# A change to a kernel

A Trainium2 kernel in raw Bass. Each change is traced through the code before it is run; then its result is given, and at the end why.

## The inputs

From the reference program:

~~~python
kernel_name = 'mk_pixart_seq_d1_seqx_r2_222b25'
~~~

The reference program's inputs, by name, type and shape:

~~~text
x: float32 [16, 256, 512]
cond_1024: float32 [16, 512]
ctx_1024: float32 [16, 256, 512]
L0_xcond_ln1_w: float32 [1024, 512]
L0_xcond_ln1_b: float32 [1024]
L0_xcond_ln2_w: float32 [1024, 512]
L0_xcond_ln2_b: float32 [1024]
L0_xcond_ln3_w: float32 [1024, 512]
L0_xcond_ln3_b: float32 [1024]
L0_xcond_qkv_w: float32 [1536, 512]
L0_xcond_sa_out_w: float32 [512, 512]
L0_xcond_q_w: float32 [512, 512]
L0_xcond_k_w: float32 [512, 512]
L0_xcond_v_w: float32 [512, 512]
L0_xcond_ca_out_w: float32 [512, 512]
L0_xcond_ffn_w1: float32 [2048, 512]
L0_xcond_ffn_b1: float32 [2048]
L0_xcond_ffn_w2: float32 [512, 2048]
L0_xcond_ffn_b2: float32 [512]
~~~

## The kernel

This version passes the check below. Parts that the changes do not touch are left out, as marked.

~~~python
from contextlib import ExitStack
import concourse.bass as bass
import numpy as np
from concourse import mybir
F32 = mybir.dt.float32
F32R = mybir.dt.float32r
ACT = mybir.ActivationFunctionType
ALU = mybir.AluOpType
AX = mybir.AxisListType
P = 128
EPS = 1e-5
ROPE_BASE = 10000.0
MATS = "qkvo"
KC = 4
T = 2
LAG = 13
WARM_START, WARM_X = 14, 14
LOW = 5
EARLY = 8
BY_ACT = 2
NE = 3
def stage_order(B):
    N = 2 * B
    places = {}
    def put(place, *step):
        places.setdefault(place, []).append(step)
    def weight_rows(place, rows, gap, lead):
        for n, row in enumerate(rows):
            put(place + gap * n - lead, "w_load", *row)
            put(place + gap * n, "w_high", *row)
            put(place + gap * n + LOW, "w_low", *row)
    def layer_rows(layer, m):
        return [(layer, m, c) for c in range(KC)]
    def spread(first, count, units):
        last = {}
        for n, unit in enumerate(units):
            place = first + n * count // len(units)
            put(place, *unit)
            last[unit[:4]] = place
        return last
    def project(m, i, t):
        return [("project", m, i, t, c) for c in range(KC)]
    def turns(last):
        for step, place in last.items():
            put(place + 5, "rope_high", *step[1:])
            put(place + 7, "rope_low", *step[1:])
            put(place + 7, "spill", *step[1:])
    def shares(*stretches):
        last = {}
        for first, count, units in stretches:
            last.update(spread(first, count, units))
        return last
# ... lines 53 to 114 left out
        if i == N - 2:
            weight_rows(p + 2, [("ffn", k, 0) for k in (4, 0, 2, 5, 6, 7, 1, 3)], 6, 15)
    for G in range(2 * N):
        turn = 32 if G < 2 * B else 30
        for n, kind in ((24, "log"), (25, "max_split"), (turn, "max_turn"), (turn + 1, "max_copy"), (turn + 2, "max_rows")):
            put(24 * G + n, kind, G)
    for quad in range(2, 4 * N):
        put(12 * quad - 20, "stack", "k", quad)
        put(12 * quad - 17, "stack", "q", quad)
    for G in range(2 * N):
        place = 3 * (8 * G + LAG + 8) + 2
        for n, kind in enumerate(("mix", "o_split", "o_low")):
            put(place + n, kind, G)
    rows = {m: layer_rows(0, m) for m in MATS}
    yield ("warm", WARM_START)
    yield ("ones",)
    for h in range(2):
        yield ("mod_load", 0, h, None)
        if h == 0:
# ... lines 134 to 143 left out
    def split(m, cs):
        for c in cs:
            yield ("w_high", *rows[m][c])
            yield ("w_low", *rows[m][c])
    def rotated(m, t):
        for kind in ("rope_high", "rope_low", "spill"):
            yield (kind, m, 0, t)
# ... lines 151 to 168 left out
    yield from (step for step in early if step[0] == "stats")
    for c in range(KC - 1):
        yield ("w_high", *rows["v"][c])
    yield from project("k", 0, 0)
    yield from (step for step in early if step[0] == "norm")
    yield from rotated("k", 0)
    yield ("w_high", *rows["v"][KC - 1])
    yield from project("q", 0, 0)
    yield from (step for step in early if step[0] == "scale")
    yield from rotated("q", 0)
    yield ("stack", "k", 0)
    for c in range(2):
        yield ("w_low", *rows["v"][c])
    yield from project("k", 0, 1)
    yield ("stack", "q", 0)
    yield from rotated("k", 1)
    for c in range(2, KC):
        yield ("w_low", *rows["v"][c])
    x_turns = [step for step in early if step[0] in turns_of_x]
    yield from project("q", 0, 1)
# ... lines 189 to 197 left out
    HEADS = 16 * N
# ... lines 199 to 212 left out
def block_kernel(nc, x, condT, ctxT, lnT, lnb, attnT, w1T, b1, w2T, b2, cos, sin, pick, ident_in, x1, x2, out):
    B, L, D = x.shape
    H = 2 * pick.shape[1]
    HD = D // H
    HALF = HD // 2
    F = b1.shape[1] * P
    HG = H // 2
    FC = F // P
    ROWS = 3 * HD
    OH = 4
    MROWS = ROWS + 2
    N_ITEMS = 2 * B
    order = list(stage_order(B))
    kinds = {}
    nth = {}
    for step in order:
        kinds[step[0]] = kinds.get(step[0], 0) + 1
        nth[step] = kinds[step[0]]
    products, raw_turn = {}, {}
    for step in order:
# ... lines 233 to 244 left out
    NW = 4
    slot_loads, turn = [0] * NW, 0
    for step in order:
# ... lines 248 to 257 left out
    for step in order:
        if step in raw_turn:
# ... lines 260 to 263 left out
    for step in order:
# ... lines 265 to 269 left out
    NB = 3
    score_users = [step for step in order if step[0] in ("scores", "weigh", "max_turn", "mix")]
    score_turn = {step: n for n, step in enumerate(score_users)}
    NS = 5
    with ExitStack() as whole:
        turned = {m: nc.dram_tensor(f"{m}_turned", (2, D, 2, L), F32, kind="Internal").ap() for m in "qk"}
        def sem(name):
            return whole.enter_context(nc.semaphore(name))
        def keep(name, shape, dt=F32):
            return whole.enter_context(nc.sbuf_tensor(name, shape, dt))
        ident = keep("ident", [P, P])
# ... lines 281 to 288 left out
        def early_hidden(c):
            return v_kept[c // 2][:, c % 2, :]
        def hidden_row(k):
            c = k // 2
            if k % 2 == 0:
                return w1T[:, c * P:(c + 1) * P].rearrange("(k p) f -> p k f", p=P)
            return w2T[c * P:(c + 1) * P, :]
        def hidden_view(k, raw):
            return raw.rearrange("p (k f) -> p k f", k=KC) if k % 2 == 0 else raw
        w_split = sem("w_split")
        with ExitStack() as stage:
            def sb(name, shape, dt=F32):
                return stage.enter_context(nc.sbuf_tensor(name, shape, dt))
# ... lines 302 to 315 left out
            NT = 2
            rot_hi, rot_lo = (sb(f"rot_{part}", [P, NT, 2, L], F32R) for part in ("hi", "lo"))
            NQ = 6
            qT = sb("qT", [MROWS, NQ, OH, L], F32R)
            kT = sb("kT", [MROWS, NQ, OH, L], F32R)
            NV = 3
            v_sb = [sb(f"v_sb{n}", [P, T, D]) if n == (N_ITEMS - 1) % NV else v_kept[(N_ITEMS - 2 - n) % NV == 0] for n in range(NV)]
            neg_max = [sb(f"neg_max{n}", [P, T, HG]) for n in range(2)]
            total = [sb(f"total{n}", [P, T, HG]) for n in range(2)]
            log_sb = sb("log_sb", [P, T, HG])
            shift = sb("shift", [P, T, HG])
            max_parts = sb("max_parts", [P, T, ROWS])
            max_rows = [sb(f"max_rows{n}", [2 * HG, L], F32R) for n in range(2)]
            NP = 9
            prob = sb("prob", [P, NP, T, L])
            o_hi = sb("o_hi", [P, KC, L], F32R)
            o_lo = sb("o_lo", [P, KC, L], F32R)
            def psum(name, n):
                return stage.enter_context(nc.psum_tensor(name, [P, n, 512], F32))
# ... lines 335 to 339 left out
            first_q = [v_sb[1 + c // 2][:, c % 2, :] for c in range(KC)]
            first_q_in = [sem(f"first_q_in{c}") for c in range(KC)]
            mod_parts = [prob_row[:, 2 * KC * D:(2 * KC + 1) * D], w_raw[:, 0, :], w_raw[:, 0, :]]
            small_in = {name: sem(f"{name}_in") for name in ("cond", "lnb", "ident", "cos", "sin")}
            x_in, res_in, ctx_in = (sem(n) for n in ("x_in", "res_in", "ctx_in"))
            raw_in = [sem(f"raw_in{n}") for n in range(NW)]
            spilled = {m: [sem(f"spilled_{m}{t}") for t in range(T)] for m in "qk"}
            stack_in = {m: [sem(f"stack_{m}{n}") for n in range(4)] for m in "qk"}
            max_rows_in = [sem(f"max_rows_in{n}") for n in range(2)]
            STACKS = {"q": 2, "k": 3}
            mod_done, mod_turned, x_turned, product_done, scores_done, max_turned, weigh_done, mix_done, rows_used = (
                sem(n) for n in ("mod_done", "mod_turned", "x_turned", "product_done", "scores_done",
                                 "max_turned", "weigh_done", "mix_done", "rows_used"))
            mod_copied = sem("mod_copied")
            w_hi_done, x_full, x_hi_done, ctx_hi_done, rot_hi_done, v_done, maxes_copied, exp_done, total_done, log_done, o_hi_done = (
                sem(n) for n in ("w_hi_done", "x_full", "x_hi_done", "ctx_hi_done", "rot_hi_done", "v_done",
                                 "maxes_copied", "exp_done", "total_done", "log_done", "o_hi_done"))
            parts_cleared = sem("parts_cleared")
            cond_padded = sem("cond_padded")
            early_done, early_kept = sem("early_done"), sem("early_kept")
            constants_set, ones_set, mod_summed, mod_added, norm_stats, norm_means, norm_var, x_normed, x_low_done, ctx_low_done = (
                sem(n) for n in ("constants_set", "ones_set", "mod_summed", "mod_added", "norm_stats", "norm_means", "norm_var",
                                 "x_normed", "x_low_done", "ctx_low_done"))
            cos_done, rope_taken, max_done, shift_done, max_hi_done, max_split, o_lo_done, res_added = (
                sem(n) for n in ("cos_done", "rope_taken", "max_done", "shift_done", "max_hi_done",
                                 "max_split", "o_lo_done", "res_added"))
            rstd_done, rope_added, rot_lo_done = (sem(n) for n in ("rstd_done", "rope_added", "rot_lo_done"))
            def by_halves(w, row, m):
                if m not in ("q", "k"):
                    return w[:, row, :]
                return w[:, row, :].rearrange("p (s h d) -> p h s d", s=2, d=HALF)
            def bank(step):
                return bank_turn[step] % NB
            def bank_left(step):
                n = bank_turn[step] - NB
                if n < 0:
                    return None
                old = bank_users[n]
                if old[0] == "project":
                    m, i, t = old[1:4]
                    if m == "v":
                        return v_done, values[i, t]
                    if m == "o":
                        return res_added, sums[i, t]
                    return rope_taken, ropes[m, i, t]
                if old[0] == "turn_x":
                    return x_full, nth[old]
                if old[0] == "mod":
                    return mod_copied, nth[old]
                if old[0] == "early":
                    return early_kept, nth[old]
                return mod_summed, nth[old]
            def score_bank(step):
                return score_turn[step] % NS
            def scores_left(step):
                n = score_turn[step] - NS
                if n < 0:
                    return None
                old = score_users[n]
                return {"scores": total_done, "weigh": exp_done, "max_turn": maxes_copied, "mix": o_lo_done}[old[0]], nth[old]
            def sides(m, i):
                if m == "o":
                    return o_hi, o_lo
                if i < B and i % 2 == 0 or B <= i < N_ITEMS and m in "kv" or i == N_ITEMS + 1:
                    return ctx_hi, ctx_lo
                return x_hi, x_lo
            def x_users(i):
                before = i - 2 if i < B or i > N_ITEMS else i - 1
                readers = "qkv" if before < B else "q" if i <= N_ITEMS else "kv"
                return max(products[m, before, t] for m in readers for t in range(T))
            def raw_row(layer, m, c):
                if (layer, m) == (0, "q"):
                    return first_q[c], first_q_in[c], 16
                slot, loads = raw_turn["w_load", layer, m, c]
                return w_raw[:, slot, :], raw_in[slot], 16 * loads
            def raw_left(step):
                old = raw_before[step]
                if old is None:
                    return None
                if old[0] == "w_load":
                    return w_split, nth["w_low", *old[1:]]
                return mod_turned, nth["mod_turn", *old[1:3]]
            def x_ready(m, i, c):
                if m == "o":
                    return o_lo_done, 2 * i + c // 2 + 1
                half = c // 2
                if m in "kv" and i >= B:
                    return ctx_low_done, 2 * (i - B) + half + 1
                return x_low_done, nth["x_low", i, half]
            def last_use(m, layer, c):
                return nth["project", m, layer * B + B - 1, 1, c]
            def rot_free(n):
                m, i, t = list(ropes)[n - 1 - NT]
                return spilled[m][t], 32 * (i + 1)
            def attention_tensor(eng):
                for step in order:
                    kind = step[0]
                    if step in bank_turn:
                        if left := bank_left(step):
                            eng.wait_ge(*left)
                    if step in score_turn:
                        if left := scores_left(step):
                            eng.wait_ge(*left)
                    if kind == "warm":
                        eng.wait_ge(parts_cleared, 1)
                        for _ in range(step[1]):
                            eng.matmul(ps_s[0:ROWS, 0, 0:ROWS], max_parts[:, 0, 0:ROWS], max_parts[:, 1, 0:ROWS], start=True, stop=True)
                    elif kind == "mod":
                        n, h = step[1:]
                        if n == 0 and h == 0:
                            eng.wait_ge(small_in["cond"], 16)
                            eng.wait_ge(cond_padded, 1)
                        for c in range(KC):
                            if n:
                                slot, loads = raw_turn["mod_load", n, h, c]
                                eng.wait_ge(raw_in[slot], 16 * loads)
                                row = w_raw[:, slot, :]
                            else:
# ... lines 458 to 516 left out
                    elif kind == "max_turn":
                        G = step[1]
                        eng.wait_ge(max_split, G + 1)
                        for t in range(T):
                            ins = eng.transpose(ps_s[0:2 * HG, score_bank(step), t * P:(t + 1) * P],
                                                max_parts[:, t, 0:2 * HG], ident[:, :])
                        ins.then_inc(max_turned, 1)
                    elif kind == "weigh":
                        n = step[1]
                        quad, j = divmod(n, OH)
                        if n % HG == 0:
                            G = n // HG
                            eng.wait_ge(max_rows_in[G % 2], 16 * (G // 2 + 1))
                        if n == 0:
                            eng.wait_ge(ones_set, 1)
                        for t in range(T):
                            ins = eng.matmul(ps_s[:, score_bank(step), t * L:(t + 1) * L], kT[:, quad % NQ, j, t * P:(t + 1) * P],
                                             qT[:, quad % NQ, j, :], start=True, stop=True)
                        ins.then_inc(weigh_done, 1)
                    elif kind == "mix":
                        G = step[1]
                        i, g = divmod(G, 2)
                        b = score_bank(step)
                        if g == 0:
                            eng.wait_ge(v_done, values[i, 1])
                        for c in (2 * g, 2 * g + 1):
                            eng.wait_ge(exp_done, OH * (KC * i + c + 1))
                            cols = slice((c % 2) * L, (c % 2 + 1) * L)
                            for k in range(T):
# ... lines 546 to 548 left out
                                                     v_sb[i % NV][:, k, c * P + j * HD:c * P + (j + 1) * HD],
                                                     prob[:, n % NP, k, :], start=k == 0, stop=k == T - 1)
                            ins.then_inc(mix_done, 1)
            def attention_scalar(eng):
                eng.preload_act_table_set("natural_log_exp_and_others")
                eng.dma_start(ident[:, :], ident_in).then_inc(small_in["ident"], 16)
                eng.dma_start(ln_b[:, :, :], lnb).then_inc(small_in["lnb"], 16)
                for step in order:
                    kind = step[0]
                    if kind == "w_high":
# ... lines 559 to 568 left out
                        if layer == "ffn":
                            eng.wait_ge(product_done, products[MATS[m // KC], 2 * B - 1, 1])
                        eng.activation(by_halves(w_hi, row, m), raw, ACT.Copy).then_inc(w_hi_done, 1)
                    elif kind == "mod_copy":
                        n, h = step[1:]
                        eng.wait_ge(mod_done, nth[step])
                        if h:
                            eng.wait_ge(mod_turned, nth[step] - 1)
                        eng.activation(mod_parts[n], ps_g[:, bank(("mod", n, h)), :], ACT.Copy).then_inc(mod_copied, 1)
                        if n == 0 and h == 0:
                            eng.dma_start(cos_sb[:, :], cos).then_inc(small_in["cos"], 16)
# ... lines 580 to 595 left out
                    elif kind == "x_high":
                        i, half = step[1:]
                        eng.wait_ge(x_full, nth[step])
                        if i >= 2 and half == 0:
                            eng.wait_ge(product_done, x_users(i))
                        ks = slice(2 * half, 2 * half + 2)
                        eng.activation(sides("q", i)[0][:, ks, :], xT[:, ks, :], ACT.Copy).then_inc(x_hi_done, 1)
                    elif kind == "ctx_split":
                        i = step[1]
# ... lines 605 to 607 left out
                        for half in range(2):
                            ks = slice(2 * half, 2 * half + 2)
                            eng.activation(ctx_hi[:, ks, :], xT[:, ks, :], ACT.Copy).then_inc(ctx_hi_done, 1)
                    elif kind == "rope_high":
                        n = ropes[step[1:]]
                        eng.wait_ge(rope_added, n)
                        if n > NT:
                            eng.wait_ge(*rot_free(n))
                        eng.activation(rot_hi[:, n % NT, :, :], rope_c[n % 2][:, :, :], ACT.Copy).then_inc(rot_hi_done, 1)
                    elif kind == "max_copy":
                        G = step[1]
                        eng.wait_ge(max_turned, G + 1)
                        if G >= 2:
                            eng.wait_ge(max_rows_in[G % 2], 16 * (G // 2))
                        eng.activation(max_rows[G % 2][:, :], ps_s[0:2 * HG, score_bank(("max_turn", G)), 0:L],
                                       ACT.Copy).then_inc(maxes_copied, 1)
                    elif kind == "max_rows":
                        G = step[1]
                        eng.wait_ge(maxes_copied, G + 1)
                        if G >= NQ // 2:
                            eng.wait_ge(weigh_done, HG * (G - NQ // 2 + 1))
                        first = 2 * G % NQ
                        into = qT[ROWS:MROWS, first:first + 2, :, :]
                        eng.dma_start(into.rearrange("p g h l -> p (g h) l").bitcast(F32),
                                      max_rows[G % 2][:, :].bitcast(F32)).then_inc(max_rows_in[G % 2], 16)
                    elif kind == "total":
                        n = step[1]
                        G, j = divmod(n, HG)
                        eng.wait_ge(max_done, n + 1)
                        if j == 0 and G >= 2:
                            eng.wait_ge(log_done, G - 1)
                        scores = ps_s[:, score_bank(("scores", n)), :]
                        for t in range(T):
                            ins = eng.activation(scores[:, t * L:(t + 1) * L], scores[:, t * L:(t + 1) * L], ACT.Exp,
                                                 bias=neg_max[G % 2][:, t, j:j + 1], accum_out=total[G % 2][:, t, j:j + 1])
                        ins.then_inc(total_done, 1)
                    elif kind == "log":
                        G = step[1]
                        eng.wait_ge(total_done, HG * (G + 1))
                        if G:
                            eng.wait_ge(shift_done, G)
                        eng.activation(log_sb[:, :, :], total[G % 2][:, :, :], ACT.Ln).then_inc(log_done, 1)
                    elif kind == "weigh":
                        n = step[1]
                        eng.wait_ge(weigh_done, n + 1)
                        if n >= NP:
                            eng.wait_ge(mix_done, (n - NP) // OH + 1)
                        eng.activation(prob[:, n % NP, :, :].rearrange("p t l -> p (t l)"), ps_s[:, score_bank(step), :],
                                       ACT.Exp).then_inc(exp_done, 1)
                    elif kind == "o_split":
                        G = step[1]
# ... lines 659 to 662 left out
                        eng.activation(o_hi[:, 2 * g:2 * g + 2, :], ps_s[:, score_bank(("mix", G)), :].rearrange("p (c l) -> p c l", l=L),
                                       ACT.Copy).then_inc(o_hi_done, 1)
                eng.preload_act_table_set("gelu_and_others")
            def attention_vector(eng):
                eng.memset(max_parts[:, :, 0:ROWS], 0.0).then_inc(parts_cleared, 1)
                eng.memset(neg_half[:, :], -0.5).then_inc(constants_set, 1)
                eng.memset(cond_sb[:, KC * B:(KC + 1) * B], 0.0).then_inc(cond_padded, 1)
                for step in order:
                    kind = step[0]
                    if kind == "stats":
                        i, t = step[1:]
                        eng.wait_ge(x_in, 16 * (i + 1))
                        if i:
                            eng.wait_ge(norm_means, T * i)
                        eng.bn_stats(stats[:, t, :], xn[:, t, :]).then_inc(norm_stats, 1)
                    elif kind == "norm":
                        i = step[1]
                        eng.wait_ge(norm_stats, T * (i + 1))
                        if i:
                            eng.wait_ge(x_normed, T * i)
                        for t in range(T):
                            eng.bn_aggr(mv[:, t, :], stats[:, t, :]).then_inc(norm_means, 1)
                        eng.wait_ge(norm_means, T * (i + 1))
                        if i:
                            eng.wait_ge(rstd_done, i)
                        eng.tensor_scalar(rstd_in[:, :], mv[:, :, 1], EPS, None, ALU.add).then_inc(norm_var, 1)
                    elif kind == "scale":
                        i, t = step[1:]
                        eng.wait_ge(rstd_done, i + 1)
                        eng.tensor_scalar(xn[:, t, :], xn[:, t, :], mv[:, t, 0:1], rstd[:, t:t + 1],
                                          ALU.subtract, ALU.mult).then_inc(x_normed, 1)
                    elif kind == "mod_add":
                        n, h = step[1:]
                        if n == 0 and h == 0:
                            eng.wait_ge(small_in["lnb"], 16)
                        eng.wait_ge(mod_turned, nth[step])
                        mine = gb[:, n, h * KC:(h + 1) * KC, :]
                        of_chunk = ps_g[:, bank(("mod_turn", n, h)), :].rearrange("p (k c b) -> p k b c", c=KC, b=2 * B)
                        before = ln_b[:, n, h * KC:(h + 1) * KC].unsqueeze(2).broadcast_to([P, KC, B])
                        eng.tensor_reduce(mine, of_chunk[:, :, 0:B, :], AX.X, ALU.add).then_inc(mod_summed, 1)
                        eng.wait_ge(mod_summed, nth[step])
                        if h == 0:
                            eng.scalar_tensor_tensor(mine, mine, 1.0, before, ALU.add, ALU.add).then_inc(mod_added, 1)
                        else:
                            eng.tensor_tensor(mine, mine, before, ALU.add).then_inc(mod_added, 1)
                    elif kind == "w_low":
                        layer, m, c = step[1:]
                        raw = raw_row(layer, m, c)[0]
                        row = m if layer == "ffn" else MATS.index(m) * KC + c
                        eng.wait_ge(w_hi_done, nth["w_high", layer, m, c])
                        eng.tensor_tensor(by_halves(w_lo, row, m), raw, by_halves(w_hi, row, m).bitcast(F32),
                                          ALU.subtract).then_inc(w_split, 1)
                    elif kind == "ones":
                        eng.memset(kT[ROWS:MROWS, :, :, :].bitcast(F32), 1.0).then_inc(ones_set, 1)
                    elif kind == "project" and step[1] in "qk" and step[4] == KC - 1:
                        m, i, t = step[1:4]
                        n = ropes[m, i, t]
                        b = bank(("project", m, i, t, 0))
                        if n == 1:
                            eng.wait_ge(small_in["cos"], 16)
                            eng.wait_ge(small_in["sin"], 16)
                        eng.wait_ge(product_done, products[m, i, t])
                        if n > 2:
# ... lines 726 to 750 left out
                    elif kind == "scores":
# ... lines 752 to 754 left out
                        if j == 0 and G >= 2:
                            eng.wait_ge(max_split, G - 1)
                        eng.tensor_reduce(neg_max[G % 2][:, :, j], ps_s[:, score_bank(step), :].rearrange("p (t l) -> p t l", l=L),
                                          AX.X, ALU.max, negate=True).then_inc(max_done, 1)
                    elif kind == "max_split":
                        G = step[1]
                        eng.wait_ge(max_done, HG * (G + 1))
                        if G:
                            eng.wait_ge(max_turned, G)
                        eng.wait_ge(log_done, G + 1)
                        eng.tensor_tensor(shift[:, :, :], neg_max[G % 2][:, :, :], log_sb[:, :, :], ALU.subtract).then_inc(shift_done, 1)
                        eng.wait_ge(shift_done, G + 1)
                        eng.tensor_reduce(max_parts[:, :, 0:HG].bitcast(F32R), shift[:, :, :].unsqueeze(3), AX.X,
                                          ALU.max).then_inc(max_hi_done, 1)
                        eng.wait_ge(max_hi_done, G + 1)
                        eng.tensor_tensor(max_parts[:, :, HG:2 * HG], shift[:, :, :], max_parts[:, :, 0:HG],
                                          ALU.subtract).then_inc(max_split, 1)
                    elif kind == "o_low":
                        G = step[1]
                        eng.wait_ge(o_hi_done, G + 1)
                        chunks = slice(2 * (G % 2), 2 * (G % 2) + 2)
                        eng.tensor_tensor(o_lo[:, chunks, :], ps_s[:, score_bank(("mix", G)), :].rearrange("p (c l) -> p c l", l=L),
                                          o_hi[:, chunks, :].bitcast(F32), ALU.subtract).then_inc(o_lo_done, 1)
                    elif kind == "x_low" and step[1] == 1:
                        i, half = step[1:]
                        ks = slice(2 * half, 2 * half + 2)
                        eng.wait_ge(x_hi_done, nth["turn_x", i, half])
                        hi, lo = sides("q", i)
                        eng.tensor_tensor(lo[:, ks, :], xT[:, ks, :], hi[:, ks, :].bitcast(F32), ALU.subtract).then_inc(x_low_done, 1)
                    elif kind == "turn_x" and step[1] >= BY_ACT:
                        i, half = step[1:]
                        layer, b = divmod(i, B)
                        if half == 0:
                            eng.wait_ge(mod_added, nth["mod_add", layer, 1])
                            if i < B or i >= N_ITEMS:
                                eng.wait_ge(x_low_done, nth["x_low", i - 1, 1])
                            else:
                                eng.wait_ge(ctx_low_done, 2 * (i - B + 1))
# ... lines 793 to 835 left out
                def load_x(i):
                    layer, b = divmod(i, B)
                    if i:
                        eng.wait_ge(x_turned, nth["turn_x", i - 1, 1])
                    if layer:
                        eng.wait_ge(x_out, 16 * (i - B + 1))
                    eng.dma_start(xn[:, :, :], (x, x1, x2)[layer][b].rearrange("(t p) d -> p t d", p=P)).then_inc(x_in, 16)
# ... lines 843 to 926 left out
        with ExitStack() as stage:
            def sb(name, shape, dt=F32):
                return stage.enter_context(nc.sbuf_tensor(name, shape, dt))
            U = 4 * P
            UT = U // P
            NU = B * L // U
            PER = U // L
            PAIRS = FC // 2
            W_PLACE = {1: 0, 2: 1, 4: 2, 5: 3, 6: 4, 7: 5, 3: 6}
            X_PLACE = {n: n - 1 for n in range(1, 8)}
            PRODUCTS = ((1, 2, 5, 6), (7,), (4, 3))
            BANK = {5: 1, 3: 1, 2: 2}
            OPENS = (1, 5, 2)
            X_ORDER = (1, 2, 3, 7, 5, 6, 4)
            NX = len(X_ORDER)
            WF = 2 * P
            cw_hi, cw_lo = ([sb(f"cw_{part}{n}", [P, 7 * WF], F32R) for n in range(2)] for part in ("hi", "lo"))
            s_sb = sb("s_sb", [P, 4, WF])
            NR = 4
# ... lines 946 to 956 left out
            def factors(part, kept):
                return [[kept[:, n // 2, 2 * (n % 2):2 * (n % 2) + 2, :] if s == 0 and n < 4 else sb(f"xf_{part}{s}{n}", [P, 2, L], F32R)
                         for n in range(7)] for s in range(2)]
            xf_hi, xf_lo = factors("hi", xx_hi), factors("lo", xx_lo)
            NH = 3
# ... lines 962 to 965 left out
            ps_y = stage.enter_context(nc.psum_tensor("ps_y", [P, UT, 512], F32))
            ps_h = stage.enter_context(nc.psum_tensor("ps_h", [P, 4, 512], F32))
# ... lines 968 to 977 left out
            def down_row(c):
                return 2 * c + 1 if 2 * c + 1 < EARLY else c + EARLY // 2 if c + EARLY // 2 < 4 * KC else 2 * (c + EARLY // 2 - 4 * KC)
            def up_place(c):
                n = c - EARLY // 2
                return divmod(n, 3) if n < 6 else (1, n - 6) if n < 9 else (0, n - 9)
            def up_row(c):
                if 2 * c < EARLY:
                    return w_hi[:, 2 * c, :], w_lo[:, 2 * c, :]
                buffer, n = up_place(c)
                cols = slice(n * D, (n + 1) * D)
                return cw_hi[buffer][:, cols], cw_lo[buffer][:, cols]
            def row_of(k):
                if k % 2 == 0:
                    return up_row(k // 2)
                return w_hi[:, down_row(k // 2), :], w_lo[:, down_row(k // 2), :]
            def factor_buffer(p):
                return (p + 1) % 2
            def pair_raw(p, n):
                return 2 * FC - EARLY + 2 * p + n
            def hidden_order():
                ahead = EARLY
                def next_x(u, first):
                    if u == NU:
                        return []
                    halves = [(j, half) for j in range(PER) for half in range(2)]
                    steps = [(place, ("norm", u, j)) for j, place in enumerate((2, 6))]
                    steps += [(place, ("scale", u, j)) for j, place in enumerate((3, 7))]
                    steps += [(place, ("turn", u, *jh)) for jh, place in zip(halves, (4, 5, 8, 9))]
                    steps += [(place, ("factor_low", u, n)) for n, place in enumerate((8, 9, 11, 12, 13, 14, 15))]
                    steps += [(place, ("factor", u, n)) for n, place in enumerate((6, 7, 10, 11, 12, 13, 14))]
                    if first == 0:
                        steps = [(place + (place < 10) - (step[0].startswith("factor") and step[2] == NX - 1), step) for place, step in steps]
                    return steps
# ... lines 1011 to 1048 left out
            def bank(p, n):
                return BANK[n] if n in BANK else 3 * (p % 2)
            def ups(p, n):
                return FC - NE + 7 * p + n
            def chunk_up(c):
                return c - NE + 1
            def gelus(a):
                if a < FC:
                    return a + 1
                p, n = divmod(a - FC, 2)
                return FC + 3 * p + 2 + n
            def downs(a):
                u, c = divmod(a, FC)
                if c == FC - 1:
                    return y_done, UT * (u + 1)
                return down_done, a + 1 - u
            def turned(u, j, half):
                return 2 * (PER * (u - 1) + j) + half + 1
# ... lines 1067 to 1144 left out
            def weights_free(p):
                return ups(p - 2, 7) if p >= 2 else chunk_up(FC - 1) if p else chunk_up(FC - 4)
            def split_free(k):
                if k % 2 == 0:
                    c = k // 2
                    return max((chunk_up(old) for old in range(EARLY // 2, c) if up_place(old) == up_place(c)), default=0)
                row = down_row(k // 2)
                return chunk_up(row // 2) if NE <= row // 2 < EARLY // 2 else 0
            def hidden_scalar(eng):
                def round_hidden(a):
                    if a >= NH:
                        eng.wait_ge(*downs(a - NH))
                    eng.activation(h_hi[a % NH][:, :], h_sb[a % 2][:, :], ACT.Copy).then_inc(h_hi_done, 1)
                def copy_sum(p, n):
                    eng.wait_ge(up_done, ups(p, (1, 4, 5)[n]))
                    eng.activation(u_sb[n][:, :], ps_h[:, bank(p, 1), 0:L], ACT.Copy).then_inc(u_copied, 1)
                def second_chunk(p):
                    a = FC + 2 * p + 1
                    c = a % FC
                    eng.wait_ge(c_done, 3 * p + 3)
                    eng.activation(h_sb[1][:, :], h_sb[1][:, :], ACT.Gelu, bias=b1_sb[:, c:c + 1]).then_inc(gelu_done, 1)
                    eng.wait_ge(gelu_done, gelus(a))
                    round_hidden(a)
# ... lines 1168 to 1239 left out
            def factor_of(n):
                return (xb[0][0], xb[0][1], xb[1][1], t_sb, xb[1][0], t_sb, xb[0][1])[n]
            def factor_ready(u, n):
                if n < 3:
                    return fx_full, turned(u, *((0, 0), (0, 1), (1, 1))[n])
                return t_done, 4 * (u - 1) + n - 2
            def hidden_vector(eng):
                eng.memset(half_sb[:, :], -0.5).then_inc(half_set, 1)
                def rest_of_hidden(a):
                    eng.wait_ge(h_hi_done, a + 1)
                    eng.tensor_tensor(h_lo[a % NH][:, :], h_sb[a % 2][:, :], h_hi[a % NH][:, :].bitcast(F32),
                                      ALU.subtract).then_inc(h_lo_done, 1)
# ... lines 1252 to 1323 left out
                def residual(u, j):
                    eng.wait_ge(fres_in[j], 16 * (u + 1))
                    for t in range(j * T, (j + 1) * T):
                        eng.tensor_tensor(f_res[t], f_res[t], b2_sb[:, :], ALU.add).then_inc(b2_added, 1)
# ... lines 1328 to 1370 left out
                def load_residual(u):
                    if u in (0, NU - 1):
                        eng.wait_ge(x_out, 16 * N_ITEMS)
                    for j in range(PER):
                        into = res if j == 0 else f_more
                        if u == 0 and j:
                            eng.wait_ge(gelu_done, NE)
                        eng.dma_start(into[:, :, :], x2[u * PER + j].rearrange("(t p) d -> p t d", p=P)).then_inc(fres_in[j], 16)
                def load_x(u, j):
                    n = PER * (u - 1) + j
                    if n:
                        eng.wait_ge(fx_turned, 2 * n)
                    else:
                        eng.wait_ge(gelu_done, 2)
                    if u == NU - 1:
                        eng.wait_ge(x_out, 16 * N_ITEMS)
                    eng.dma_start(xn[:, :, :], x2[u * PER + j].rearrange("(t p) d -> p t d", p=P)).then_inc(fx_in, 16)
                def load_row(n):
                    k = n + EARLY if n < 2 * FC - EARLY else 2 * ((n - (2 * FC - EARLY)) % FC ^ 1)
                    if n >= NR:
                        old = n - NR
                        if old < 2 * FC - EARLY:
                            eng.wait_ge(f_split, old + 1)
                        else:
                            eng.wait_ge(cw_lo_done, 3 * ((old - (2 * FC - EARLY)) // 2 + 1))
                    eng.dma_start(hidden_view(k, raw[n % NR][:, :]), hidden_row(k)).then_inc(fraw_in[n % NR], 16)
# ... lines 1397 to 1434 left out
def rope_tables(length, half):
    inv_freq = (1.0 / np.float32(ROPE_BASE) ** (np.arange(half, dtype=np.float32) / np.float32(half))).astype(np.float32)
    ang = np.arange(length, dtype=np.float32)[None, :] * np.tile(inv_freq, P // half)[:, None]
    by = (2 * half) ** -0.25
    return (np.cos(ang) * by).astype(np.float32), (np.sin(ang) * by).astype(np.float32)
def kernel(x, cond_1024, ctx_1024, L0_xcond_ln1_w, L0_xcond_ln1_b, L0_xcond_ln2_w, L0_xcond_ln2_b,
# ... lines 1441 to 1445 left out
    B, L, D = a["x"].shape
    half = 16
    cos, sin = rope_tables(L, half)
# ... lines 1449 to 1453 left out
    arrays = {
# ... lines 1455 to 1466 left out
        "pick": np.tile(np.eye(D // (2 * half) // 2, dtype=np.float32), (2, 1)),
# ... lines 1468 to 1471 left out
    ins = [nc.dram_tensor(f"in_{n}", v.shape, mybir.dt.from_np(v.dtype), kind="ExternalInput").ap() for n, v in arrays.items()]
    x1, x2 = (nc.dram_tensor(n, (B, L, D), F32, kind="Internal").ap() for n in ("x_after_self", "x_after_cross"))
    out = nc.dram_tensor("out_y", (B, L, D), F32, kind="ExternalOutput").ap()
# ... lines 1475 to 1478 left out
~~~

## The check

Each version is built for the chip and then run in the instruction-level simulator with its race detector on. The run must end, and the outputs must be finite and agree with the reference within bounds. A version can fail by a data race, a semaphore race, a deadlock, NaN or inf, wrong values, a read of memory that it has not written, or a refusal by the build. The simulator fills memory that was never written with NaN and refuses most reads of bytes that still belong to an earlier tile.

## Change 1, to the kernel above

~~~diff
--- before.py
+++ after.py
@@ -115,8 +115,7 @@
         if i == N - 2:
             weight_rows(p + 2, [("ffn", k, 0) for k in (4, 0, 2, 5, 6, 7, 1, 3)], 6, 15)
     for G in range(2 * N):
-        turn = 32 if G < 2 * B else 30
-        for n, kind in ((24, "log"), (25, "max_split"), (turn, "max_turn"), (turn + 1, "max_copy"), (turn + 2, "max_rows")):
+        for n, kind in ((24, "log"), (25, "max_split"), (32, "max_turn"), (33, "max_copy")):
             put(24 * G + n, kind, G)
     for quad in range(2, 4 * N):
         put(12 * quad - 20, "stack", "k", quad)
@@ -127,7 +126,6 @@
             put(place + n, kind, G)
     rows = {m: layer_rows(0, m) for m in MATS}
     yield ("warm", WARM_START)
-    yield ("ones",)
     for h in range(2):
         yield ("mod_load", 0, h, None)
         if h == 0:
@@ -172,16 +170,22 @@
     yield from project("k", 0, 0)
     yield from (step for step in early if step[0] == "norm")
     yield from rotated("k", 0)
+    for slot in range(2):
+        yield ("select", slot)
     yield ("w_high", *rows["v"][KC - 1])
     yield from project("q", 0, 0)
     yield from (step for step in early if step[0] == "scale")
     yield from rotated("q", 0)
+    for slot in range(2, 4):
+        yield ("select", slot)
     yield ("stack", "k", 0)
     for c in range(2):
         yield ("w_low", *rows["v"][c])
     yield from project("k", 0, 1)
     yield ("stack", "q", 0)
     yield from rotated("k", 1)
+    for slot in range(4, 6):
+        yield ("select", slot)
     for c in range(2, KC):
         yield ("w_low", *rows["v"][c])
     x_turns = [step for step in early if step[0] in turns_of_x]
@@ -220,7 +224,7 @@
     FC = F // P
     ROWS = 3 * HD
     OH = 4
-    MROWS = ROWS + 2
+    MROWS = ROWS + 2 * HG
     N_ITEMS = 2 * B
     order = list(stage_order(B))
     kinds = {}
@@ -324,8 +328,8 @@
             total = [sb(f"total{n}", [P, T, HG]) for n in range(2)]
             log_sb = sb("log_sb", [P, T, HG])
             shift = sb("shift", [P, T, HG])
-            max_parts = sb("max_parts", [P, T, ROWS])
-            max_rows = [sb(f"max_rows{n}", [2 * HG, L], F32R) for n in range(2)]
+            max_parts = sb("max_parts", [P, T, MROWS])
+            select = sb("select", [P, HG])
             NP = 9
             prob = sb("prob", [P, NP, T, L])
             o_hi = sb("o_hi", [P, KC, L], F32R)
@@ -340,25 +344,25 @@
             first_q = [v_sb[1 + c // 2][:, c % 2, :] for c in range(KC)]
             first_q_in = [sem(f"first_q_in{c}") for c in range(KC)]
             mod_parts = [prob_row[:, 2 * KC * D:(2 * KC + 1) * D], w_raw[:, 0, :], w_raw[:, 0, :]]
-            small_in = {name: sem(f"{name}_in") for name in ("cond", "lnb", "ident", "cos", "sin")}
+            small_in = {name: sem(f"{name}_in") for name in ("cond", "lnb", "ident", "cos", "sin", "select")}
             x_in, res_in, ctx_in = (sem(n) for n in ("x_in", "res_in", "ctx_in"))
             raw_in = [sem(f"raw_in{n}") for n in range(NW)]
             spilled = {m: [sem(f"spilled_{m}{t}") for t in range(T)] for m in "qk"}
             stack_in = {m: [sem(f"stack_{m}{n}") for n in range(4)] for m in "qk"}
-            max_rows_in = [sem(f"max_rows_in{n}") for n in range(2)]
+            rows_placed = [sem(f"rows_placed_by_{by}") for by in ("scalar", "vector")]
             STACKS = {"q": 2, "k": 3}
             mod_done, mod_turned, x_turned, product_done, scores_done, max_turned, weigh_done, mix_done, rows_used = (
                 sem(n) for n in ("mod_done", "mod_turned", "x_turned", "product_done", "scores_done",
                                  "max_turned", "weigh_done", "mix_done", "rows_used"))
             mod_copied = sem("mod_copied")
-            w_hi_done, x_full, x_hi_done, ctx_hi_done, rot_hi_done, v_done, maxes_copied, exp_done, total_done, log_done, o_hi_done = (
+            w_hi_done, x_full, x_hi_done, ctx_hi_done, rot_hi_done, v_done, exp_done, total_done, log_done, o_hi_done = (
                 sem(n) for n in ("w_hi_done", "x_full", "x_hi_done", "ctx_hi_done", "rot_hi_done", "v_done",
-                                 "maxes_copied", "exp_done", "total_done", "log_done", "o_hi_done"))
+                                 "exp_done", "total_done", "log_done", "o_hi_done"))
             parts_cleared = sem("parts_cleared")
             cond_padded = sem("cond_padded")
             early_done, early_kept = sem("early_done"), sem("early_kept")
-            constants_set, ones_set, mod_summed, mod_added, norm_stats, norm_means, norm_var, x_normed, x_low_done, ctx_low_done = (
-                sem(n) for n in ("constants_set", "ones_set", "mod_summed", "mod_added", "norm_stats", "norm_means", "norm_var",
+            constants_set, select_set, mod_summed, mod_added, norm_stats, norm_means, norm_var, x_normed, x_low_done, ctx_low_done = (
+                sem(n) for n in ("constants_set", "select_set", "mod_summed", "mod_added", "norm_stats", "norm_means", "norm_var",
                                  "x_normed", "x_low_done", "ctx_low_done"))
             cos_done, rope_taken, max_done, shift_done, max_hi_done, max_split, o_lo_done, res_added = (
                 sem(n) for n in ("cos_done", "rope_taken", "max_done", "shift_done", "max_hi_done",
@@ -394,9 +398,10 @@
             def scores_left(step):
                 n = score_turn[step] - NS
                 if n < 0:
-                    return None
+                    return []
                 old = score_users[n]
-                return {"scores": total_done, "weigh": exp_done, "max_turn": maxes_copied, "mix": o_lo_done}[old[0]], nth[old]
+                done = {"scores": (total_done,), "weigh": (exp_done,), "max_turn": rows_placed, "mix": (o_lo_done,)}[old[0]]
+                return [(by, nth[old]) for by in done]
             def sides(m, i):
                 if m == "o":
                     return o_hi, o_lo
@@ -438,7 +443,7 @@
                         if left := bank_left(step):
                             eng.wait_ge(*left)
                     if step in score_turn:
-                        if left := scores_left(step):
+                        for left in scores_left(step):
                             eng.wait_ge(*left)
                     if kind == "warm":
                         eng.wait_ge(parts_cleared, 1)
@@ -518,17 +523,18 @@
                         G = step[1]
                         eng.wait_ge(max_split, G + 1)
                         for t in range(T):
-                            ins = eng.transpose(ps_s[0:2 * HG, score_bank(step), t * P:(t + 1) * P],
-                                                max_parts[:, t, 0:2 * HG], ident[:, :])
+                            ins = eng.transpose(ps_s[0:MROWS, score_bank(step), t * P:(t + 1) * P],
+                                                max_parts[:, t, :], ident[:, :])
                         ins.then_inc(max_turned, 1)
                     elif kind == "weigh":
                         n = step[1]
                         quad, j = divmod(n, OH)
                         if n % HG == 0:
                             G = n // HG
-                            eng.wait_ge(max_rows_in[G % 2], 16 * (G // 2 + 1))
+                            for placed in rows_placed:
+                                eng.wait_ge(placed, G + 1)
                         if n == 0:
-                            eng.wait_ge(ones_set, 1)
+                            eng.wait_ge(select_set, NQ)
                         for t in range(T):
                             ins = eng.matmul(ps_s[:, score_bank(step), t * L:(t + 1) * L], kT[:, quad % NQ, j, t * P:(t + 1) * P],
                                              qT[:, quad % NQ, j, :], start=True, stop=True)
@@ -549,9 +555,20 @@
                                                      v_sb[i % NV][:, k, c * P + j * HD:c * P + (j + 1) * HD],
                                                      prob[:, n % NP, k, :], start=k == 0, stop=k == T - 1)
                             ins.then_inc(mix_done, 1)
+            def place_rows(eng, G, n):
+                eng.wait_ge(max_turned, G + 1)
+                if G >= NQ // 2:
+                    eng.wait_ge(weigh_done, HG * (G - NQ // 2 + 1))
+                into = qT[ROWS:MROWS, (2 * G + n) % NQ, :, :]
+                rows = ps_s[ROWS:MROWS, score_bank(("max_turn", G)), 0:L].unsqueeze(1).broadcast_to([2 * HG, OH, L])
+                if n == 0:
+                    eng.activation(into, rows, ACT.Copy).then_inc(rows_placed[0], 1)
+                else:
+                    eng.tensor_copy(into, rows).then_inc(rows_placed[1], 1)
             def attention_scalar(eng):
                 eng.preload_act_table_set("natural_log_exp_and_others")
                 eng.dma_start(ident[:, :], ident_in).then_inc(small_in["ident"], 16)
+                eng.dma_start(select[ROWS:MROWS, :], pick).then_inc(small_in["select"], 16)
                 eng.dma_start(ln_b[:, :, :], lnb).then_inc(small_in["lnb"], 16)
                 for step in order:
                     kind = step[0]
@@ -616,20 +633,14 @@
                         eng.activation(rot_hi[:, n % NT, :, :], rope_c[n % 2][:, :, :], ACT.Copy).then_inc(rot_hi_done, 1)
                     elif kind == "max_copy":
                         G = step[1]
-                        eng.wait_ge(max_turned, G + 1)
-                        if G >= 2:
-                            eng.wait_ge(max_rows_in[G % 2], 16 * (G // 2))
-                        eng.activation(max_rows[G % 2][:, :], ps_s[0:2 * HG, score_bank(("max_turn", G)), 0:L],
-                                       ACT.Copy).then_inc(maxes_copied, 1)
-                    elif kind == "max_rows":
-                        G = step[1]
-                        eng.wait_ge(maxes_copied, G + 1)
-                        if G >= NQ // 2:
-                            eng.wait_ge(weigh_done, HG * (G - NQ // 2 + 1))
-                        first = 2 * G % NQ
-                        into = qT[ROWS:MROWS, first:first + 2, :, :]
-                        eng.dma_start(into.rearrange("p g h l -> p (g h) l").bitcast(F32),
-                                      max_rows[G % 2][:, :].bitcast(F32)).then_inc(max_rows_in[G % 2], 16)
+                        place_rows(eng, G, 0)
+                    elif kind == "select":
+                        slot = step[1]
+                        if slot == 0:
+                            eng.wait_ge(small_in["select"], 16)
+                        first = slot % 2 * OH
+                        eng.activation(kT[ROWS:MROWS, slot, :, :], select[ROWS:MROWS, first:first + OH].unsqueeze(2).broadcast_to([2 * HG, OH, L]),
+                                       ACT.Copy).then_inc(select_set, 1)
                     elif kind == "total":
                         n = step[1]
                         G, j = divmod(n, HG)
@@ -664,7 +675,7 @@
                                        ACT.Copy).then_inc(o_hi_done, 1)
                 eng.preload_act_table_set("gelu_and_others")
             def attention_vector(eng):
-                eng.memset(max_parts[:, :, 0:ROWS], 0.0).then_inc(parts_cleared, 1)
+                eng.memset(max_parts[:, :, :], 0.0).then_inc(parts_cleared, 1)
                 eng.memset(neg_half[:, :], -0.5).then_inc(constants_set, 1)
                 eng.memset(cond_sb[:, KC * B:(KC + 1) * B], 0.0).then_inc(cond_padded, 1)
                 for step in order:
@@ -712,8 +723,8 @@
                         eng.wait_ge(w_hi_done, nth["w_high", layer, m, c])
                         eng.tensor_tensor(by_halves(w_lo, row, m), raw, by_halves(w_hi, row, m).bitcast(F32),
                                           ALU.subtract).then_inc(w_split, 1)
-                    elif kind == "ones":
-                        eng.memset(kT[ROWS:MROWS, :, :, :].bitcast(F32), 1.0).then_inc(ones_set, 1)
+                    elif kind == "max_copy":
+                        place_rows(eng, step[1], 1)
                     elif kind == "project" and step[1] in "qk" and step[4] == KC - 1:
                         m, i, t = step[1:4]
                         n = ropes[m, i, t]
@@ -764,10 +775,10 @@
                         eng.wait_ge(log_done, G + 1)
                         eng.tensor_tensor(shift[:, :, :], neg_max[G % 2][:, :, :], log_sb[:, :, :], ALU.subtract).then_inc(shift_done, 1)
                         eng.wait_ge(shift_done, G + 1)
-                        eng.tensor_reduce(max_parts[:, :, 0:HG].bitcast(F32R), shift[:, :, :].unsqueeze(3), AX.X,
+                        eng.tensor_reduce(max_parts[:, :, ROWS:ROWS + HG].bitcast(F32R), shift[:, :, :].unsqueeze(3), AX.X,
                                           ALU.max).then_inc(max_hi_done, 1)
                         eng.wait_ge(max_hi_done, G + 1)
-                        eng.tensor_tensor(max_parts[:, :, HG:2 * HG], shift[:, :, :], max_parts[:, :, 0:HG],
+                        eng.tensor_tensor(max_parts[:, :, ROWS + HG:MROWS], shift[:, :, :], max_parts[:, :, ROWS:ROWS + HG],
                                           ALU.subtract).then_inc(max_split, 1)
                     elif kind == "o_low":
                         G = step[1]
~~~

### Trace

1. The diff in order.
 - `stage_order`: the turn moves to place 32 for every G, `max_copy` to 33. The `max_rows` and `ones` steps go. Six `("select", slot)` steps enter the prologue.
 - `MROWS = ROWS + 2 * HG` changes the height of `qT` and `kT`.
 - `max_parts` widens to MROWS columns. `max_rows` goes and `select` [P, HG] comes.
 - Semaphores: `max_rows_in`, `maxes_copied` and `ones_set` go. `rows_placed` (two), `select_set` and `small_in["select"]` come.
 - `scores_left` returns a list.
 - `max_turn` transposes all MROWS columns. `weigh` waits on both `rows_placed` and on `select_set`.
 - `place_rows` runs on the scalar and vector engines. Scalar gains the `select` load and copies.
 - The vector memset covers all of `max_parts`, and the split is written at columns ROWS onward.

2. Sizes. `half = 16` gives HD 32. KC 4 chunks of 128 give D 512, so `pick` is eye(8) tiled twice, [16, 8]. H is 16, HG 8, ROWS 96, MROWS 112. T 2 gives L 256. Partitions 96 to 111 hold the new rows, starting at a quadrant boundary. Two `max_rows` buffers of 1024 bytes per partition go, while `max_parts` grows by 2*16*4 = 128 bytes and `select` costs 32. Space shrinks.

3. Arithmetic. Before, K rows 96 and 97 were ones and Q rows 96 and 97 were one head's high and low shift. Now `kT[96 + r, slot, j, :]` is `pick[r, slot % 2 * 4 + j]`, and `qT[96 + r, slot, j, :]` is transposed row r for every j. The product over r picks r = h and r = h + 8 with h = 4*(slot % 2) + j. Columns 96 to 103 of `max_parts` are the high parts and 104 to 111 the low parts, so the sum is high plus low of head h. Does slot parity match the quad? `quad % NQ` with NQ 6 keeps parity, and n = 4*quad + j gives n % 8 = 4*(quad % 2) + j. The head index agrees for n = 0 (slot 0, head 0), n = 30 (quad 7, slot 1, head 6) and later trips.

4. Never-written bytes. The transpose reads `max_parts[:, t, :]`, all 112 columns. `eng.memset(max_parts[:, :, :], 0.0)` covers columns 0 to 95; the reduce and the subtract cover 96 to 111. The tensor queue waits `parts_cleared` in `warm` and `max_split` at each turn. Output rows 0 to 95 are zero and unread. `warm` still reads only columns below 96, all cleared. Every byte has a writer.

5. K selection rows. The scalar queue starts `eng.dma_start(select[ROWS:MROWS, :], pick)`, and slot 0 waits `small_in["select"]` at 16, the full count. Six activations then write slots 0 to 5, each adding one to `select_set`; the first `weigh` waits for `NQ` = 6. The input broadcast is [16, 4, 256] from SBUF, and the output has the same shape in F32R. These rows are not rewritten in the lines shown. The stack DMAs are left out; the old memset of these rows likewise shared `kT` with them. Removing `ones_set` loses nothing, since this wait replaces it.

6. Q rows. G = 0 fills slots 0 (scalar) and 1 (vector); G = 1 fills 2 and 3; G = 2 fills 4 and 5; G = 3 returns to 0 and 1. Could G = 3 overwrite rows still read? `eng.wait_ge(weigh_done, HG * (G - NQ // 2 + 1))` is 8 at G = 3, so all of group 0's weighs are complete. At G = 4 it is 16. Both engines take the wait. In the other direction, the first weigh of G waits G + 1 on each of the two semaphores. Each has one incrementing engine, so no foreign increment can satisfy it.

7. PSUM reuse. `scores_left` for an old `max_turn` returns both `rows_placed` semaphores with `nth` = G + 1, and the tensor queue loops over them. An empty list replaces None and the loop skips it. The bank is not rewritten until both copies have finished. `max_parts` itself is protected by `max_turned` in `max_split`, as before. The removed `maxes_copied` guarded the old bank and staging buffer; the staging buffer is gone. The removed DMA wait on `max_rows_in` guarded only that buffer and the Q rows now covered by `rows_placed`.

8. Operand legality. The transpose output is [112, 128] fp32 at columns t*128, 256 of 512 in one bank. Scalar and vector may read PSUM; each has one PSUM input. A step of 0 in a free dimension is an ordinary access pattern, and partitions come from dim 0 with unit step on both sides. `tensor_copy` writes 4-byte F32R to SBUF, the dtype the vector's `w_low` subtraction also writes. Rounding occurs at this write where it formerly occurred at `max_rows`. The matmul's contraction of 112 fits the array.

9. Can the vector queue now block a cycle? At `max_copy` (24G + 33) it needs `max_turned` G + 1, issued at 24G + 32 by the tensor queue. That turn needs `max_split` G + 1, at 24G + 25 on the vector queue, already past. It also needs the bank of the score user five places earlier in `score_users`. If that is `scores`, the vector's reduction is at that same earlier step, and the scalar's `total` had the same place relation to `max_copy` in the earlier groups of the old order. If it is `mix` of G - 2, its place is 3*(8(G - 2) + 21) + 2 = 24G + 17 and `o_low` is at 24G + 19, before the turn. Place 32 was already used for G < 2B; the later groups now follow that spacing. Exact places of `total` and `weigh` are in left-out lines. The `weigh_done` wait of 8(G - 2) names weighs of group G - 3, and the mix spacing indicates these are issued well before. No cycle appears.

10. Both engines read the same bank: is that a conflict? Scalar and vector each wait `max_turned`, then read `ps_s[96:112, bank, 0:256]`, and nothing orders the two reads. The Trainium skill's PSUM page says a ScalarE read with a VectorE read of one bank and quadrant at once raises a collision on the chip. So on silicon this is a genuine hazard. For a race detector, two reads change no bytes and their order cannot alter a value; each is ordered after the transpose and before the next tensor write. Whether the simulator counts simultaneous reads as a bank conflict is not shown. In the printed attention code other shared reads are ordered, but by data: `total` needs `neg_max`, `o_low` needs `o_hi`. They settle nothing about the detector. This remains the one open risk.

11. Remaining names. `max_copy` is now handled on scalar with n = 0 and on vector with n = 1; `select` only on scalar. No printed line still uses a removed semaphore. attention_gpsimd and attention_sync are left out.

12. Weighing. Selection algebra, initial writes, slot reuse, bank reuse and space close by quoted lines. The riskiest access is the paired PSUM read in `place_rows`. Its writes on either side are closed by `eng.wait_ge(max_turned, G + 1)` and by `scores_left` returning both semaphores. Only a detector that objects to two concurrent reads would stop it, as B. The forecast is a pass, with that reservation.

Verdict before the run: it passes the check (chance of passing: 70 in 100).

### Result

The version failed with a data race.

~~~text
PsumBankConflict: PSUM bank conflict (core 0): Activation READ(ps_s) and the earlier DVE READ(ps_s) both use PSUM bank 1, partitions 96-127, and nothing orders them: the earlier instruction is DVE instruction #80 and engine Activation is only synchronized with DVE instructions through #78.
Prior Instruction I-17208 : DVE TensorCopy wait:S[max_turned]>=1 out=[dt.float32r@qT_set+590848:[[6144, 16], [1, 1024]]] in=[dt.float32@ps_s_set+246272:[[2560, 16], [0, 4], [1, 256]]]  update:S[rows_placed_by_vector]++1
Current Instruction I-12738 : ACT Activation wait:S[max_turned]>=1 out=[dt.float32r@qT_set+589824:[[6144, 16], [1, 1024]]] in=[dt.float32@ps_s_set+246272:[[2560, 16], [0, 4], [1, 256]], 0, 1, 0] func=ActivationFunctionType.Copy  update:S[rows_placed_by_scalar]++1
~~~

## Trying a fix

Step 10 found this fault. DVE #80 is the `tensor_copy` for slot 1 and the ACT read is slot 0's copy; both wait only `max_turned` >= 1 and read bank 1, partitions 96-127, while ACT knows DVE through #78. A wait between the two copies is missing.

~~~diff
--- before.py
+++ after.py
@@ -565,4 +565,5 @@
                     eng.activation(into, rows, ACT.Copy).then_inc(rows_placed[0], 1)
                 else:
+                    eng.wait_ge(rows_placed[0], G + 1)
                     eng.tensor_copy(into, rows).then_inc(rows_placed[1], 1)
             def attention_scalar(eng):
~~~

The vector copy of group G now starts after the scalar copy has completed, since only that copy raises `rows_placed[0]`, once per group. The scalar copy waits for no vector work at its own or a later step, so no cycle should form. Later `scalar` increments follow those counted. Space is unchanged. The remaining risk is a second fault, at a later group or in a left-out line, that the first conflict hid. Chance of passing: 85 in 100.

The patched version passed the check.

The run confirms that one wait between the two reads satisfies the check; the patched version was not run on a chip. The patch cures the fault and keeps both engines and every change to the rows. It gives up the overlap of the two copies of one group. The mirrored wait, scalar on `rows_placed[1]`, would order the same pair; it was not run.

## Why change 1 failed

The rule that decides the case is that accesses by two engines to one PSUM bank and 32-partition quadrant must be ordered, reads included; the Trainium skill's PSUM page says so. Before the change only the scalar copy into `max_rows` read the turned bank.

A chip could be harmed too, where the two reads overlap in time: that page's measurements have such reads raise `PSUM_COLLISION`, with mostly wrong data. This kernel on a chip: not run.

The trace in hindsight. Step 10 found the exact pair and left it as the open risk, but leaned to a pass on a wrong ground: "For a race detector, two reads change no bytes and their order cannot alter a value". That assumed an ordinary memory race. On PSUM the colliding reads themselves can return wrong data, as the page cited in that same step states. That fact, with no wait between the copies, spoke for a failure before the run.

Step 12 repeats the error by forecasting a pass "with that reservation". Step 8 tested the legality of each engine's PSUM read alone, so it could not show the pair.

Step 10 also left out nearby evidence: in the passing kernel the turned bank had one reader, and the Q rows were filled by a DMA from SBUF. The change added the second PSUM reader; the patched version keeps it, behind a wait. The counts in steps 2, 3, 6 and 9 recheck.

To carry over. When a change splits the evacuation of one PSUM bank between ScalarE and VectorE, look for an order, by one wait or a chain of waits, between the two engines' accesses to the same 32-partition quadrant. Two reads there still conflict when nothing orders them.
